# First full raw-semaphore version of the gated cross-attention plus shared and routed expert kernel, with hardware loops on all five engines

A Trainium2 kernel in raw Bass, reviewed for correctness before it was run.

## The reference

~~~python
import numpy as np
import jax
import jax.numpy as jnp
def _softmax(x, axis=-1):
    return jax.nn.softmax(x, axis=axis)
def _gelu(x):
    return jax.nn.gelu(x, approximate=True)
def _silu(x):
    return jax.nn.silu(x)
def _sigmoid(x):
    return jax.nn.sigmoid(x)
def _layernorm(x, axis=-1, eps=1e-05):
    m = jnp.mean(x, axis=axis, keepdims=True)
    v = jnp.var(x, axis=axis, keepdims=True)
    return (x - m) / jnp.sqrt(v + eps)
def _scatter_add(tgt, idx, src, axis=0):
    return tgt.at[idx].add(src)
def _segment_sum(src, seg, n):
    return jax.ops.segment_sum(src, seg, n)
kernel_name = 'mk_flamingo_gated_d1_seqx_r4_1da69b'
def setup_inputs(seed: int=0):
    np.random.seed(seed)
    _w = jnp.asarray
    def _rec_inputs():
        import jax
        import jax.numpy as jnp
        _rk = jax.random.key(seed)
        x = -7.109e-05 + 0.9999 * jax.random.normal(jax.random.fold_in(_rk, 1), (4, 512, 512), jnp.float32)
        _lenS = 512 - jax.random.randint(jax.random.fold_in(_rk, 7), (4,), 0, max(1, 512 // 4) + 1, jnp.int32)
        _lenS2 = 512 - jax.random.randint(jax.random.fold_in(_rk, 8), (4,), 0, max(1, 512 // 4) + 1, jnp.int32)
        _ctx_512P = jax.random.normal(jax.random.fold_in(_rk, 11), (4, 16, 128), jnp.float32)
        _ctx_512c = jax.random.dirichlet(jax.random.fold_in(_rk, 511), 0.3 * jnp.ones((16,), jnp.float32), (4, 512))
        _ctx_512t = jnp.einsum('bsk,bkd->bsd', _ctx_512c, _ctx_512P)
        _ctx_512t = _ctx_512t * jax.lax.rsqrt(jnp.mean(jnp.square(_ctx_512t)) + 1e-12) * 0.953939
        ctx_512 = 2.81802e-05 + 1.00001 * (_ctx_512t + 0.3 * jax.random.normal(jax.random.fold_in(_rk, 611), (4, 512, 128), jnp.float32))
        _g = jax.random.normal(jax.random.fold_in(_rk, 9001), (2, 1), jnp.float32)
        _g = jnp.sign(_g) * jnp.maximum(jnp.abs(_g), 1.0) + (_g == 0) * 1.0
        g_xattn = _g[0]
        g_ffn = _g[1]
        return (x, ctx_512, g_xattn, g_ffn)
    x, ctx_512, g_xattn, g_ffn = _rec_inputs()
    def _L0_xattn_setup():
        import jax, jax.numpy as jnp
        import numpy as np
        EPS = 1e-06
        IMAGE_DIMS = 512
        key = jax.random.key(seed)
        k1, k2, k3 = jax.random.split(key, 3)
        B, I, J, D = (16, 512, 512, 128)
        p = jax.random.normal(k1, (B, I, J), dtype=jnp.float32)
        k_v = jax.random.normal(k2, (B, J, D), dtype=jnp.float32)
        W_k = jax.random.normal(k3, (D, D), dtype=jnp.float32) * (1.0 / np.sqrt(D))
        b_k = jnp.zeros((D,), dtype=jnp.float32)
        ln_gamma = jnp.ones((J,), dtype=jnp.float32)
        ln_beta = jnp.zeros((J,), dtype=jnp.float32)
        return {'p': p, 'k_v': k_v, 'W_k': W_k, 'b_k': b_k, 'ln_gamma': ln_gamma, 'ln_beta': ln_beta}
    _L0_xattn_all = _L0_xattn_setup()
    _L0_xattn_in = {k: v for k, v in _L0_xattn_all.items() if k in ('W_k', 'b_k', 'ln_gamma', 'ln_beta')}
    del _L0_xattn_all
    def _L0_ffn_setup():
        import jax, jax.numpy as jnp
        import numpy as np
        TOP_K = 2
        CAPACITY_FACTOR = 1.0
        def _ffn(x, w1, w2):
            h = x @ w1
            x1, x2 = jnp.split(h, 2, axis=-1)
            return x1 * jax.nn.silu(x2) @ w2
        key = jax.random.key(seed)
        ks = jax.random.split(key, 6)
        B, S, D, F, E_r, E_s = (4, 512, 512, 256, 7, 1)
        sc_in = 1.0 / np.sqrt(D)
        sc_mid = 1.0 / np.sqrt(F)
        return {'x': jax.random.normal(ks[0], (B, S, D), dtype=jnp.float32), 'gate_w': jax.random.normal(ks[1], (D, E_r), dtype=jnp.float32) * sc_in, 'expert_bias': jnp.zeros((E_r,), dtype=jnp.float32), 'shared_w1': jax.random.normal(ks[2], (E_s, D, 2 * F), dtype=jnp.float32) * sc_in, 'shared_w2': jax.random.normal(ks[3], (E_s, F, D), dtype=jnp.float32) * sc_mid, 'routed_w1': jax.random.normal(ks[4], (E_r, D, 2 * F), dtype=jnp.float32) * sc_in, 'routed_w2': jax.random.normal(ks[5], (E_r, F, D), dtype=jnp.float32) * sc_mid}
    _L0_ffn_all = _L0_ffn_setup()
    _L0_ffn_in = {k: v for k, v in _L0_ffn_all.items() if k in ('gate_w', 'expert_bias', 'shared_w1', 'shared_w2', 'routed_w1', 'routed_w2')}
    del _L0_ffn_all
    return {'x': x, 'ctx_512': ctx_512, 'g_xattn': g_xattn, 'g_ffn': g_ffn, 'L0_xattn_W_k': _L0_xattn_in['W_k'], 'L0_xattn_b_k': _L0_xattn_in['b_k'], 'L0_xattn_ln_gamma': _L0_xattn_in['ln_gamma'], 'L0_xattn_ln_beta': _L0_xattn_in['ln_beta'], 'L0_ffn_gate_w': _L0_ffn_in['gate_w'], 'L0_ffn_expert_bias': _L0_ffn_in['expert_bias'], 'L0_ffn_shared_w1': _L0_ffn_in['shared_w1'], 'L0_ffn_shared_w2': _L0_ffn_in['shared_w2'], 'L0_ffn_routed_w1': _L0_ffn_in['routed_w1'], 'L0_ffn_routed_w2': _L0_ffn_in['routed_w2']}
def reference(x, ctx_512, g_xattn, g_ffn, L0_xattn_W_k, L0_xattn_b_k, L0_xattn_ln_gamma, L0_xattn_ln_beta, L0_ffn_gate_w, L0_ffn_expert_bias, L0_ffn_shared_w1, L0_ffn_shared_w2, L0_ffn_routed_w1, L0_ffn_routed_w2):
    import jax
    import jax.numpy as jnp
    def _L0_xattn_ref(p, k_v, W_k, b_k, ln_gamma, ln_beta):
        import jax, jax.numpy as jnp
        import numpy as np
        EPS = 1e-06
        IMAGE_DIMS = 512
        kv = k_v @ W_k.T + b_k
        out = jnp.einsum('bij,bjd->bid', p, kv)
        scale = IMAGE_DIMS ** (-0.5)
        sim = jnp.einsum('bid,bjd->bij', out, kv) * scale
        mu = jnp.mean(sim, axis=-1, keepdims=True)
        var = jnp.var(sim, axis=-1, keepdims=True)
        sim = (sim - mu) * jax.lax.rsqrt(var + EPS) * ln_gamma + ln_beta
        attn = jax.nn.softmax(sim, axis=-1)
        return attn
    def _L0_ffn_ref(x, gate_w, expert_bias, shared_w1, shared_w2, routed_w1, routed_w2):
        import jax, jax.numpy as jnp
        import numpy as np
        TOP_K = 2
        CAPACITY_FACTOR = 1.0
        def _ffn(x, w1, w2):
            h = x @ w1
            x1, x2 = jnp.split(h, 2, axis=-1)
            return x1 * jax.nn.silu(x2) @ w2
        B, S, D = x.shape
        E_r = gate_w.shape[1]
        T = B * S
        capacity = max(1, int(CAPACITY_FACTOR * T / E_r))
        flat_x = x.reshape(T, D)
        shared_sum = jax.vmap(_ffn, in_axes=(None, 0, 0))(flat_x, shared_w1, shared_w2).sum(0)
        gate_logits = flat_x @ gate_w + expert_bias
        aff = jax.nn.sigmoid(gate_logits)
        _, topk_idx = jax.lax.top_k(aff, TOP_K)
        mask = (topk_idx[:, :, None] == jnp.arange(E_r)[None, None, :]).any(axis=1)
        score = jnp.where(mask, aff, -1.0).T
        _, sel_idx = jax.lax.top_k(score, capacity)
        kept = jnp.take_along_axis(mask.T, sel_idx, axis=1)
        w = jnp.where(kept, jnp.take_along_axis(aff.T, sel_idx, axis=1), 0.0)
        inp = flat_x[sel_idx]
        out = jax.vmap(_ffn)(inp, routed_w1, routed_w2)
        routed_sum = jnp.zeros_like(flat_x).at[sel_idx].add(out * w[:, :, None])
        return (shared_sum + routed_sum).reshape(B, S, D)
    x = x + jnp.tanh(g_xattn[0]) * _L0_xattn_ref(_layernorm(x, axis=-1), ctx_512, L0_xattn_W_k, L0_xattn_b_k, L0_xattn_ln_gamma, L0_xattn_ln_beta)
    x = x + jnp.tanh(g_ffn[0]) * _L0_ffn_ref(_layernorm(x, axis=-1), L0_ffn_gate_w, L0_ffn_expert_bias, L0_ffn_shared_w1, L0_ffn_shared_w2, L0_ffn_routed_w1, L0_ffn_routed_w2)
    return x
_drawn_inputs = setup_inputs
def setup_inputs(seed=0):
    import zlib
    import numpy as np
    out = dict(_drawn_inputs(seed))
    spreads = {'L0_xattn_b_k': (0.0, 2.0),
     'L0_xattn_ln_gamma': (1.0, 0.6),
     'L0_xattn_ln_beta': (0.0, 2.0),
     'L0_ffn_expert_bias': (0.0, 0.1)}
    factors = {'L0_xattn_W_k': 4.323}
    for name, (base, spread) in spreads.items():
        noise = np.random.default_rng([zlib.crc32(name.encode()), seed]).standard_normal(out[name].shape)
        drawn = base * np.exp(spread * noise) if base else spread * noise
        out[name] = jnp.asarray(drawn.astype(out[name].dtype))
    for name, factor in factors.items():
        out[name] = (out[name] * factor).astype(out[name].dtype)
    return out
~~~

## The kernel

A first version; none has passed the check yet.

The kernel computes both gated sublayers on one core with hand-placed semaphores. Attention for sequence b is interleaved with the shared expert of sequence b-1, so every engine stays busy. The input layernorm is folded into centred keys and a row scale. Routing picks the top two experts per token and finds each expert's capacity threshold with a 4-bit radix search on float bits. Matmul prefix sums give slots, and the routed experts run over gathered rows whose results are added into the output by indirect DMA.

~~~python
from contextlib import ExitStack
import numpy as np
import concourse.bass as bass
from concourse import mybir
F32 = mybir.dt.float32
F32R = mybir.dt.float32r
BF16 = mybir.dt.bfloat16
I32 = mybir.dt.int32
U32 = mybir.dt.uint32
ALU = mybir.AluOpType
ACT = mybir.ActivationFunctionType
AX = mybir.AxisListType
P = 128
NB = 4
S = 512
D = 512
C = 128
T = NB * S
TT = S // P
NT = T // P
KD = D // P
F = 256
E = 7
CAP = T // E
GE = -(-CAP // P)
GSZ = [min(P, CAP - g * P) for g in range(GE)]
SIM_SCALE2 = 512.0
EPS_SIM = 1e-6
EPS_LN = 1e-5
UNMASKED = -1e30
DIGIT = 4
ROUNDS = 32 // DIGIT
CAND = 2 ** DIGIT - 1
NV = 5
def build(nc, x, ctx_in, g_x, g_f, W_k, b_k, gamma, beta, gate_w, ebias, sw1, sw2, rw1, rw2, out):
    stack = ExitStack()
    with stack:
        def sb(name, shape, dt=F32):
            return stack.enter_context(nc.sbuf_tensor(name, shape, dt))
        def sem(name):
            return stack.enter_context(nc.semaphore(name))
        bank = [stack.enter_context(nc.psum_tensor(f"bank{i}", [P, 512], F32)) for i in range(8)]
        h_dram = nc.dram_tensor("h_rows", [T, D], F32, kind="Internal").ap()
        ident = sb("ident", [P, P])
        lower = sb("lower", [P, P], BF16)
        ones = sb("ones", [P, P], BF16)
        WkT = sb("WkT", [P, C])
        Wk_rows = sb("Wk_rows", [P, C])
        bk_col = sb("bk_col", [P, 1])
        gamma_b = sb("gamma_b", [P, S])
        beta_b = sb("beta_b", [P, S])
        gates = sb("gates", [P, 2])
        gt = sb("gt", [P, 2])
        gw = sb("gw", [P, KD, E])
        eb = sb("eb", [P, E])
        w1s = sb("w1s", [P, KD, 2 * F])
        w2s = sb("w2s", [P, 2, D])
        w1r = [sb(f"w1r{i}", [P, KD, 2 * F]) for i in range(2)]
        w2r = [sb(f"w2r{i}", [P, 2, D]) for i in range(2)]
        xs = sb("xs", [P, NT, D])
        ctxb = sb("ctxb", [P, TT, C])
        xb = sb("xb", [P, TT, D])
        ctxT = sb("ctxT", [P, S])
        kvT = sb("kvT", [P, S])
        kvsum = sb("kvsum", [P, 1])
        kvcT = sb("kvcT", [P, S])
        kvc = sb("kvc", [P, TT, C])
        xT = sb("xT", [P, TT, S])
        outT = sb("outT", [P, S])
        sq = sb("sq", [P, S])
        ssq = sb("ssq", [P, TT])
        bnx = sb("bnx", [P, TT, 6])
        mvx = sb("mvx", [P, TT, 2])
        vq = sb("vq", [P, TT])
        vs = sb("vs", [P, TT])
        rs = sb("rs", [P, TT])
        mhalf = sb("mhalf", [P, TT])
        prob = sb("prob", [P, TT, S])
        nmax = sb("nmax", [P, TT])
        esum = sb("esum", [P, TT])
        coef = sb("coef", [P, TT])
        bnh = sb("bnh", [P, TT, 6])
        mvh = sb("mvh", [P, TT, 2])
        vh = sb("vh", [P, TT])
        rh = sb("rh", [P, TT])
        h = sb("h", [P, TT, D])
        hT = sb("hT", [P, KD, S])
        th = sb("th", [P, 2, S])
        uu = sb("uu", [P, 2, S])
        gT = sb("gT", [P, 2, S])
        z = sb("z", [P, E, NT])
        zs = sb("zs", [P, E, NT])
        z2 = sb("z2", [P, E, NT])
        m1 = sb("m1", [P, NT])
        eq = sb("eq", [P, E, NT])
        key = sb("key", [P, E, NT])
        one1 = sb("one1", [P, E, NT])
        one2 = sb("one2", [P, E, NT])
        mask = sb("mask", [P, E, NT])
        pref = sb("pref", [P, E, 1])
        prefi = sb("prefi", [P, E, 1], I32)
        wt = sb("wt", [P, E, NT])
        thr = sb("thr", [P, E], I32)
        thrf = sb("thrf", [P, E], I32)
        digit = sb("digit", [P, CAND + 1], I32)
        digs = sb("digs", [P, ROUNDS, CAND + 1], I32)
        steps = sb("steps", [P, ROUNDS, CAND], I32)
        cand = sb("cand", [P, E, CAND], I32)
        fold = sb("fold", [P, E, CAND], I32)
        candf = sb("candf", [P, E, CAND], I32)
        hit = sb("hit", [P, E, CAND, NT], BF16)
        reach = sb("reach", [P, E, CAND], I32)
        dbits = sb("dbits", [P, E], I32)
        above = sb("above", [P, E, NT], BF16)
        tie = sb("tie", [P, E, NT], BF16)
        kept = sb("kept", [P, E, NT], BF16)
        tot = sb("tot", [P, E, NT])
        cum = sb("cum", [P, E, NT])
        rank = sb("rank", [P, E, NT])
        room = sb("room", [P, E])
        nofirst = sb("nofirst", [P, E, NT])
        slot = sb("slot", [P, E, NT], I32)
        slo = sb("slo", [P, E, NT], BF16)
        slf = sb("slf", [P, E, NT], I32)
        slg = sb("slg", [P, E, NT])
        iota_p = sb("iota_p", [P, P], BF16)
        iota_i = sb("iota_i", [P, P], I32)
        row_i = sb("row_i", [P, 1], I32)
        row_f = sb("row_f", [P, 1])
        tile_i = sb("tile_i", [P, NT], I32)
        tile_f = sb("tile_f", [P, NT])
        vals = sb("vals", [P, E, NT, NV])
        place = sb("place", [P, E, NT, GE * NV], BF16)
        ing = sb("ing", [P, E, NT])
        wrest = sb("wrest", [P, E, NT])
        wpart = sb("wpart", [P, E, NT], BF16)
        hot = sb("hot", [P, 2, NT, P], BF16)
        slots = sb("slots", [P, E, GE, NV])
        tokf = sb("tokf", [P, E * GE])
        tok = sb("tok", [P, E * GE], I32)
        wslot = sb("wslot", [P, E * GE])
        xg = [sb(f"xg{i}", [P, GE, D]) for i in range(2)]
        hgT = sb("hgT", [P, KD, CAP])
        yr = [sb(f"yr{i}", [P, GE, D]) for i in range(2)]
        block = stack.enter_context(nc.Block())
        ld_const = sem("ld_const")
        ld_ctx = sem("ld_ctx")
        ld_xb = sem("ld_xb")
        ld_x = [sem(f"ld_x{i}") for i in range(NB)]
        ld_sw = sem("ld_sw")
        ld_rw = [sem(f"ld_rw{i}") for i in range(2)]
        st_h = sem("st_h")
        st_out = sem("st_out")
        gath = [sem(f"gath{i}") for i in range(2)]
        scat = [sem(f"scat{i}") for i in range(2)]
        c_pool = sem("c_pool")
        c_dve = sem("c_dve")
        c_wk = sem("c_wk")
        c_wkT = sem("c_wkT")
        c_tanh = sem("c_tanh")
        p_ctxT, p_xT, p_kvT, p_kvc, p_outT, p_S = (sem(n) for n in
            ("p_ctxT", "p_xT", "p_kvT", "p_kvc", "p_outT", "p_S"))
        e_ctxT, e_xT, e_kvT, e_kvcT, e_kvc, e_outT = (sem(n) for n in
            ("e_ctxT", "e_xT", "e_kvT", "e_kvcT", "e_kvc", "e_outT"))
        e_ssq, e_vs, e_rs, e_scaled, e_logit, e_exp, e_x1, e_vh, e_rh, e_h = (sem(n) for n in
            ("e_ssq", "e_vs", "e_rs", "e_scaled", "e_logit", "e_exp", "e_x1", "e_vh", "e_rh", "e_h"))
        p_hT, p_gate, p_x2, p_x1, p_y = (sem(n) for n in ("p_hT", "p_gate", "p_x2", "p_x1", "p_y"))
        e_hT, e_z, e_th, e_u, e_g, e_y = (sem(n) for n in ("e_hT", "e_z", "e_th", "e_u", "e_g", "e_y"))
        r_sig, r_hit, r_cnt, r_tie, r_tieP, r_kept, r_keptP, r_hot, r_slot, r_idx = (sem(n) for n in
            ("r_sig", "r_hit", "r_cnt", "r_tie", "r_tieP", "r_kept", "r_keptP", "r_hot", "r_slot", "r_idx"))
        q_hgT, q_x2, q_x1, q_y = (sem(n) for n in ("q_hgT", "q_x2", "q_x1", "q_y"))
        f_hgT, f_th, f_u, f_g, f_y = (sem(n) for n in ("f_hgT", "f_th", "f_u", "f_g", "f_y"))
        def bc(ap, shape):
            return ap.broadcast_to(shape)
        counts = bank[7][:, 0:E * CAND]
        zps = bank[7][:, 0:TT * E].rearrange("p (t e) -> p t e", e=E)
        prefix_ps = bank[7][:, 128:128 + E * NT]
        above_ps = bank[6][:, 0:E * NT]
        total_ps = bank[7][:, 256:256 + E * NT]
        slots_ps = bank[7][:, 384:384 + E * GE * NV]
        @block.sync
        def _(sp):
            sp.dma_start(Wk_rows[:, :], W_k).then_inc(ld_const, 16)
            sp.dma_start(bk_col[:, :], b_k.rearrange("(p o) -> p o", o=1)).then_inc(ld_const, 16)
            sp.dma_start(ctxb[:, :, :], ctx_in[0].rearrange("(t p) c -> p t c", p=P)).then_inc(ld_ctx, 16)
            sp.dma_start(xb[:, :, :], x[0].rearrange("(t p) d -> p t d", p=P)).then_inc(ld_xb, 16)
            sp.dma_start(xs[:, 0:TT, :], x[0].rearrange("(t p) d -> p t d", p=P)).then_inc(ld_x[0], 16)
            sp.dma_start(gamma_b[:, :], gamma.rearrange("(o n) -> o n", o=1).broadcast_to([P, S])).then_inc(ld_const, 16)
            sp.dma_start(beta_b[:, :], beta.rearrange("(o n) -> o n", o=1).broadcast_to([P, S])).then_inc(ld_const, 16)
            sp.dma_start(gates[:, 0:1], g_x.rearrange("(o n) -> o n", o=1).broadcast_to([P, 1])).then_inc(ld_const, 16)
            sp.dma_start(gates[:, 1:2], g_f.rearrange("(o n) -> o n", o=1).broadcast_to([P, 1])).then_inc(ld_const, 16)
            sp.dma_start(eb[:, :], ebias.rearrange("(o n) -> o n", o=1).broadcast_to([P, E])).then_inc(ld_const, 16)
            sp.dma_start(gw[:, :, :], gate_w.rearrange("(k p) e -> p k e", p=P)).then_inc(ld_const, 16)
            for b in range(1, NB):
                sp.dma_start(xs[:, b * TT:(b + 1) * TT, :], x[b].rearrange("(t p) d -> p t d", p=P)).then_inc(ld_x[b], 16)
            sp.dma_start(w1s[:, :, :], sw1[0].rearrange("(k p) f -> p k f", p=P)).then_inc(ld_sw, 16)
            sp.dma_start(w2s[:, :, :], sw2[0].rearrange("(k p) d -> p k d", p=P)).then_inc(ld_sw, 16)
            for e in range(2):
                sp.dma_start(w1r[e][:, :, :], rw1[e].rearrange("(k p) f -> p k f", p=P)).then_inc(ld_rw[e], 16)
                sp.dma_start(w2r[e][:, :, :], rw2[e].rearrange("(k p) d -> p k d", p=P)).then_inc(ld_rw[e], 16)
            h_rows = h_dram.rearrange("(b t p) d -> b p t d", p=P, t=TT)
            out_rows = out.rearrange("b (t p) d -> b p t d", p=P)
            ctx_rows = ctx_in.rearrange("b (t p) c -> b p t c", p=P)
            x_rows = x.rearrange("b (t p) d -> b p t d", p=P)
            with sp.Fori(0, NB - 1) as b:
                sp.wait_ge(p_ctxT, b + 1)
                sp.dma_start(ctxb[:, :, :], ctx_rows[bass.ds(b + 1, 1), :, :, :].rearrange("o p t c -> (o p) t c")).then_inc(ld_ctx, 16)
                sp.wait_ge(p_xT, TT * b + TT)
                sp.dma_start(xb[:, :, :], x_rows[bass.ds(b + 1, 1), :, :, :].rearrange("o p t d -> (o p) t d")).then_inc(ld_xb, 16)
                sp.wait_ge(e_h, b + 1)
                sp.dma_start(h_rows[bass.ds(b, 1), :, :, :].rearrange("o p t d -> (o p) t d"), h[:, :, :]).then_inc(st_h, 16)
            sp.wait_ge(e_h, NB)
            sp.dma_start(h_rows[NB - 1], h[:, :, :]).then_inc(st_h, 16)
            with sp.Fori(0, NB) as b:
                sp.wait_ge(e_y, TT * b + TT)
                sp.dma_start(out_rows[bass.ds(b, 1), :, :, :].rearrange("o p t d -> (o p) t d"),
                             xs[:, bass.ds(b * TT, TT), :]).then_inc(st_out, 16)
            for e in range(2, E):
                sp.wait_ge(q_y, GE * (e - 1))
                sp.dma_start(w1r[e % 2][:, :, :], rw1[e].rearrange("(k p) f -> p k f", p=P)).then_inc(ld_rw[e % 2], 16)
                sp.dma_start(w2r[e % 2][:, :, :], rw2[e].rearrange("(k p) d -> p k d", p=P)).then_inc(ld_rw[e % 2], 16)
        @block.tensor
        def _(pe):
            def transpose(out_ap, in_ap, n=P):
                return nc.tensor.transpose(out_ap, in_ap, ident[0:n, 0:n])
            pe.wait_ge(c_pool, 4)
            pe.wait_ge(ld_const, 16 * 8)
            transpose(bank[7][:, 0:C], Wk_rows[:, :]).then_inc(c_wk, 1)
            pe.wait_ge(c_wkT, 1)
            def attention(b):
                later = not isinstance(b, int) or b > 0
                pe.wait_ge(ld_ctx, 16 * b + 16)
                if later:
                    pe.wait_ge(e_scaled, TT * b - 3)
                for t in range(TT):
                    last = transpose(bank[0][:, t * P:(t + 1) * P], ctxb[:, t, :])
                last.then_inc(p_ctxT, 1)
                def x_cols(j, bk):
                    for t in range(TT):
                        last = transpose(bank[bk][:, t * P:(t + 1) * P], xb[:, t, j * P:(j + 1) * P])
                    last.then_inc(p_xT, 1)
                if later:
                    pe.wait_ge(e_scaled, TT * b - 2)
                pe.wait_ge(ld_xb, 16 * b + 16)
                x_cols(0, 1)
                pe.wait_ge(e_ctxT, b + 1)
                if later:
                    pe.wait_ge(e_scaled, TT * b - 1)
                nc.tensor.matmul(bank[2][:, :], WkT[:, :], ctxT[:, :], start=True, stop=True).then_inc(p_kvT, 1)
                if later:
                    pe.wait_ge(e_scaled, TT * b)
                x_cols(1, 3)
                x_cols(2, 0)
                pe.wait_ge(e_kvcT, b + 1)
                pe.wait_ge(e_xT, TT * b + 1)
                for t in range(TT):
                    last = transpose(bank[1][:, t * C:(t + 1) * C], kvcT[:, t * P:(t + 1) * P])
                last.then_inc(p_kvc, 1)
                x_cols(3, 2)
                pe.wait_ge(e_kvc, b + 1)
                pe.wait_ge(e_xT, TT * b + 2)
                for j in range(TT):
                    if j >= 2:
                        pe.wait_ge(e_xT, TT * b + j + 1)
                    last = nc.tensor.matmul(bank[3][:, :], kvc[:, j, :], xT[:, j, :], start=j == 0, stop=j == TT - 1)
                last.then_inc(p_outT, 1)
                pe.wait_ge(e_outT, b + 1)
                for t in range(TT):
                    nc.tensor.matmul(bank[t][:, :], outT[:, t * P:(t + 1) * P], kvcT[:, :], start=True, stop=True).then_inc(p_S, 1)
            def shared(f):
                later = not isinstance(f, int) or f > 0
                pe.wait_ge(e_h, f + 1)
                for k in range(KD):
                    bk = 4 + k % 3
                    if k < 3 and later:
                        pe.wait_ge(e_y, TT * f - 2 + k)
                    if k == 3:
                        pe.wait_ge(e_hT, KD * f + 1)
                    for t in range(TT):
                        last = transpose(bank[bk][:, t * P:(t + 1) * P], h[:, t, k * P:(k + 1) * P])
                    last.then_inc(p_hT, 1)
                pe.wait_ge(e_hT, KD * f + KD)
                if later:
                    pe.wait_ge(e_z, f)
                for t in range(TT):
                    for k in range(KD):
                        last = nc.tensor.matmul(zps[:, t, :], hT[:, k, t * P:(t + 1) * P], gw[:, k, :],
                                                start=k == 0, stop=k == KD - 1)
                last.then_inc(p_gate, 1)
                if not later:
                    pe.wait_ge(ld_sw, 32)
                for half in range(2):
                    for part, (bk, done) in enumerate(((5 - half, p_x2), (6 - half, p_x1))):
                        if half == 1 and part == 1:
                            pe.wait_ge(e_u, 2 * f + 1)
                        col = (F if part == 0 else 0) + half * P
                        for k in range(KD):
                            last = nc.tensor.matmul(bank[bk][:, :], w1s[:, k, col:col + P], hT[:, k, :],
                                                    start=k == 0, stop=k == KD - 1)
                        last.then_inc(done, 1)
                pe.wait_ge(e_g, 2 * f + 2)
                for t in range(TT):
                    bk = (6, 4, 5, 6)[t]
                    if t == 3:
                        pe.wait_ge(e_y, TT * f + 1)
                    for k in range(2):
                        last = nc.tensor.matmul(bank[bk][:, :], gT[:, k, t * P:(t + 1) * P], w2s[:, k, :],
                                                start=k == 0, stop=k == 1)
                    last.then_inc(p_y, 1)
            attention(0)
            with pe.Fori(1, NB) as b:
                attention(b)
                shared(b - 1)
            shared(NB - 1)
            with pe.Fori(0, ROUNDS) as r:
                pe.wait_ge(r_hit, r + 1)
                for t in range(NT):
                    last = nc.tensor.matmul(counts, ones[:, :], hit[:, :, :, t], start=t == 0, stop=t == NT - 1)
                last.then_inc(r_cnt, 1)
            for given, flags, done in ((r_tie, tie, r_tieP), (r_kept, kept, r_keptP)):
                pe.wait_ge(given, 1)
                flat = flags[:, :, :].rearrange("p e t -> p (e t)")
                if flags is tie:
                    nc.tensor.matmul(above_ps, ones[:, :], above[:, :, :].rearrange("p e t -> p (e t)"), start=True, stop=True)
                nc.tensor.matmul(prefix_ps, lower[:, :], flat, start=True, stop=True)
                nc.tensor.matmul(total_ps, ones[:, :], flat, start=True, stop=True).then_inc(done, 1)
            for e in range(E):
                pe.wait_ge(r_hot, e + 1)
                for t in range(NT):
                    last = nc.tensor.matmul(slots_ps[:, e * GE * NV:(e + 1) * GE * NV], hot[:, e % 2, t, :], place[:, e, t, :],
                                            start=t == 0, stop=t == NT - 1)
                last.then_inc(r_slot, 1)
            def gathered(e, par):
                pe.wait_ge(gath[par], (e // 2 + 1) * 16 * GE if isinstance(e, int) else (e - par) * (8 * GE) + 16 * GE)
                later = not isinstance(e, int) or e > 0
                for k in range(KD):
                    if later:
                        pe.wait_ge(f_hgT, KD * e - KD + k + 1)
                    for g in range(GE):
                        last = transpose(bank[k][:, g * P:g * P + GSZ[g]], xg[par][0:GSZ[g], g, k * P:(k + 1) * P], GSZ[g])
                    last.then_inc(q_hgT, 1)
            def up(e, par):
                later = not isinstance(e, int) or e > 0
                pe.wait_ge(f_hgT, KD * e + KD)
                pe.wait_ge(ld_rw[par], 32 * (e // 2 + 1) if isinstance(e, int) else (e - par) * 16 + 32)
                for half in range(2):
                    for part, done in enumerate((q_x2, q_x1)):
                        bk = 2 * half + part
                        if later:
                            pe.wait_ge(f_y, GE * e - GE + bk + 1) if bk < GE else pe.wait_ge(f_g, 2 * e)
                        col = (F if part == 0 else 0) + half * P
                        for k in range(KD):
                            last = nc.tensor.matmul(bank[4 + bk][:, 0:CAP], w1r[par][:, k, col:col + P], hgT[:, k, :],
                                                    start=k == 0, stop=k == KD - 1)
                        last.then_inc(done, 1)
            def down(e, par):
                pe.wait_ge(f_g, 2 * e + 2)
                for g in range(GE):
                    for k in range(2):
                        last = nc.tensor.matmul(bank[4 + g][0:GSZ[g], :], gT[:, k, g * P:g * P + GSZ[g]], w2r[par][:, k, :],
                                                start=k == 0, stop=k == 1)
                    last.then_inc(q_y, 1)
            gathered(0, 0)
            pe.wait_ge(r_idx, 1)
            up(0, 0)
            with pe.Fori(1, E, 2) as e:
                gathered(e, 1)
                down(e - 1, 0)
                up(e, 1)
                gathered(e + 1, 0)
                down(e, 1)
                up(e + 1, 0)
            down(E - 1, 0)
        @block.scalar
        def _(act):
            act.wait_ge(ld_const, 16 * 8)
            nc.scalar.activation(gt[:, :], gates[:, :], ACT.Tanh).then_inc(c_tanh, 1)
            act.wait_ge(c_wk, 1)
            nc.scalar.activation(WkT[:, :], bank[7][:, 0:C], ACT.Copy).then_inc(c_wkT, 1)
            def attention_front(b):
                act.wait_ge(p_ctxT, b + 1)
                nc.scalar.activation(ctxT[:, :], bank[0][:, :], ACT.Copy).then_inc(e_ctxT, 1)
                act.wait_ge(p_kvT, b + 1)
                nc.scalar.activation(kvT[:, :], bank[2][:, :], ACT.Identity, bias=bk_col[:, 0:1],
                                     accum_out=kvsum[:, :]).then_inc(e_kvT, 1)
                act.wait_ge(p_kvc, b + 1)
                nc.scalar.activation(kvc[:, :, :].rearrange("p t c -> p (t c)"), bank[1][:, :], ACT.Copy).then_inc(e_kvc, 1)
                act.wait_ge(p_outT, b + 1)
                nc.scalar.activation(outT[:, :], bank[3][:, :], ACT.Copy).then_inc(e_outT, 1)
                for t in range(TT):
                    act.wait_ge(p_S, TT * b + t + 1)
                    nc.scalar.activation(sq[:, :], bank[t][:, :], ACT.Square, accum_out=ssq[:, t:t + 1]).then_inc(e_ssq, 1)
            def attention_exp(b):
                for t in range(TT):
                    act.wait_ge(e_logit, TT * b + t + 1)
                    nc.scalar.activation(prob[:, t, :], prob[:, t, :], ACT.Exp, bias=nmax[:, t:t + 1], scale=-1.0,
                                         accum_out=esum[:, t:t + 1]).then_inc(e_exp, 1)
            def shared(f):
                for k in range(KD):
                    act.wait_ge(p_hT, KD * f + k + 1)
                    nc.scalar.activation(hT[:, k, :], bank[4 + k % 3][:, :], ACT.Copy).then_inc(e_hT, 1)
                for half in range(2):
                    act.wait_ge(p_x2, 2 * f + half + 1)
                    nc.scalar.activation(th[:, half, :], bank[5 - half][:, :], ACT.Tanh, scale=0.5).then_inc(e_th, 1)
            attention_front(0)
            attention_exp(0)
            with act.Fori(1, NB) as b:
                attention_front(b)
                attention_exp(b)
                shared(b - 1)
            shared(NB - 1)
            act.wait_ge(e_z, NB)
            nc.scalar.activation(wt[:, :, :].rearrange("p e t -> p (e t)"), z[:, :, :].rearrange("p e t -> p (e t)"),
                                 ACT.Tanh, scale=0.5).then_inc(r_sig, 1)
            def gathered(e):
                for k in range(KD):
                    act.wait_ge(q_hgT, KD * e + k + 1)
                    nc.scalar.activation(hgT[:, k, :], bank[k][:, 0:CAP], ACT.Copy).then_inc(f_hgT, 1)
            def gate(e):
                for half in range(2):
                    act.wait_ge(q_x2, 2 * e + half + 1)
                    nc.scalar.activation(th[:, half, 0:CAP], bank[4 + 2 * half][:, 0:CAP], ACT.Tanh, scale=0.5).then_inc(f_th, 1)
            def scaled(e, par):
                if isinstance(e, int):
                    if e >= 2:
                        act.wait_ge(scat[par], 16 * GE * (e // 2))
                else:
                    act.wait_ge(scat[par], (e - par) * (8 * GE))
                for g in range(GE):
                    act.wait_ge(q_y, GE * e + g + 1)
                    w = wslot[0:GSZ[g], e * GE + g:e * GE + g + 1] if isinstance(e, int) else wslot[0:GSZ[g], bass.ds(e * GE + g, 1)]
                    nc.scalar.activation(yr[par][0:GSZ[g], g, :], bank[4 + g][0:GSZ[g], :], ACT.Copy, scale=w).then_inc(f_y, 1)
            act.wait_ge(r_idx, 1)
            gathered(0)
            gate(0)
            gathered(1)
            scaled(0, 0)
            gate(1)
            gathered(2)
            scaled(1, 1)
            gate(2)
            with act.Fori(3, E, 2) as e:
                gathered(e)
                scaled(e - 1, 0)
                gate(e)
                gathered(e + 1)
                scaled(e, 1)
                gate(e + 1)
            scaled(E - 1, 0)
        @block.gpsimd
        def _(pool):
            nc.gpsimd.memset(ident[:, :], 0.0)
            nc.gpsimd.memset(ones[:, :], 1.0).then_inc(c_pool, 1)
            nc.gpsimd.memset(mhalf[:, :], -0.5).then_inc(c_pool, 1)
            nc.gpsimd.drain()
            nc.gpsimd.affine_select(out=ident[:, :], in_=ident[:, :], compare_op=ALU.not_equal, fill=1.0, base=0,
                                    pattern=[[-1, P]], channel_multiplier=1).then_inc(c_pool, 1)
            nc.gpsimd.affine_select(out=lower[:, :], in_=ones[:, :], compare_op=ALU.is_gt, fill=0.0, base=0,
                                    pattern=[[1, P]], channel_multiplier=-1).then_inc(c_pool, 1)
            nc.gpsimd.iota(prefi[:, :, 0], [[-1, E]], base=E, channel_multiplier=0).then_inc(c_pool, 1)
            nc.gpsimd.iota(iota_i[:, :], [[1, P]], base=0, channel_multiplier=0).then_inc(c_pool, 1)
            nc.gpsimd.iota(row_i[:, :], [[0, 1]], base=0, channel_multiplier=1).then_inc(c_pool, 1)
            nc.gpsimd.iota(tile_i[:, :], [[1, NT]], base=0, channel_multiplier=0).then_inc(c_pool, 1)
            nc.gpsimd.iota(digit[:, :], [[1, CAND + 1]], base=0, channel_multiplier=0).then_inc(c_pool, 1)
            with pool.Fori(0, NB) as b:
                pool.wait_ge(e_vs, b + 1)
                nc.gpsimd.tensor_tensor(rs[:, :], vs[:, :], mhalf[:, :], ALU.pow).then_inc(e_rs, 1)
                pool.wait_ge(e_vh, b + 1)
                nc.gpsimd.tensor_tensor(rh[:, :], vh[:, :], mhalf[:, :], ALU.pow).then_inc(e_rh, 1)
            pool.wait_ge(st_h, 16 * NB)
            pool.wait_ge(r_idx, 1)
            def gather(e):
                for g in range(GE):
                    nc.gpsimd.indirect_dma_start(
                        xg[e % 2][0:GSZ[g], g, :], None, h_dram,
                        bass.IndirectOffsetOnAxis(ap=tok[0:GSZ[g], e * GE + g:e * GE + g + 1].bitcast(U32), axis=0),
                        bounds_check=T - 1).then_inc(gath[e % 2], 16)
            rows = out.rearrange("b s d -> (b s) d")
            gather(0)
            gather(1)
            pool.wait_ge(st_out, 16 * NB)
            for e in range(E):
                if e >= 1:
                    pool.wait_ge(scat[(e - 1) % 2], 16 * GE * ((e - 1) // 2 + 1))
                pool.wait_ge(f_y, GE * (e + 1))
                for g in range(GE):
                    nc.gpsimd.indirect_dma_start(
                        rows, bass.IndirectOffsetOnAxis(ap=tok[0:GSZ[g], e * GE + g:e * GE + g + 1].bitcast(U32), axis=0),
                        yr[e % 2][0:GSZ[g], g, :], None, bounds_check=T - 1, compute_op=ALU.add).then_inc(scat[e % 2], 16)
                if e + 2 < E:
                    gather(e + 2)
            for i in range(2):
                pool.wait_ge(scat[i], 16 * GE * len(range(i, E, 2)))
        @block.vector
        def _(dve):
            v = nc.vector
            def settle():
                return v.drain()
            dve.wait_ge(c_pool, 9)
            v.tensor_copy(pref[:, :, :], prefi[:, :, :])
            v.tensor_copy(iota_p[:, :], iota_i[:, :])
            v.tensor_copy(row_f[:, :], row_i[:, :])
            v.tensor_copy(tile_f[:, :], tile_i[:, :])
            v.memset(nofirst[:, :, :], 1.0)
            v.memset(thr[:, :], -2 ** 31)
            for r in range(ROUNDS):
                v.tensor_scalar(digs[:, r, :], digit[:, :], 32 - DIGIT * (r + 1), None, ALU.logical_shift_left)
            settle()
            v.memset(nofirst[:, :, 0:1], 0.0)
            v.tensor_tensor(steps[:, :, :], digs[:, :, 1:], digs[:, :, 0:CAND], ALU.bitwise_xor)
            settle()
            def tile_of(t):
                return xs[:, t, :] if isinstance(t, int) else xs[:, bass.ds(t, 1), :].rearrange("p o d -> p (o d)")
            def attention_front(b):
                for t in range(TT):
                    v.bn_stats(bnx[:, t, :], tile_of(b * TT + t))
                settle()
                for t in range(TT):
                    v.bn_aggr(mvx[:, t, :], bnx[:, t, :])
                for j, bk in enumerate((1, 3)):
                    dve.wait_ge(p_xT, TT * b + j + 1)
                    v.tensor_copy(xT[:, j, :], bank[bk][:, :]).then_inc(e_xT, 1)
                dve.wait_ge(e_kvT, b + 1)
                v.tensor_scalar(kvsum[:, :], kvsum[:, :], 1.0 / S, None, ALU.mult)
                settle()
                v.tensor_scalar(kvcT[:, :], kvT[:, :], kvsum[:, 0:1], None, ALU.subtract).then_inc(e_kvcT, 1)
                for j, bk in ((2, 0), (3, 2)):
                    dve.wait_ge(p_xT, TT * b + j + 1)
                    v.tensor_copy(xT[:, j, :], bank[bk][:, :]).then_inc(e_xT, 1)
                v.tensor_scalar(vq[:, :], mvx[:, :, 1], EPS_LN, EPS_SIM * SIM_SCALE2, ALU.add, ALU.mult)
                settle()
                dve.wait_ge(e_ssq, TT * b + TT)
                v.scalar_tensor_tensor(vs[:, :], ssq[:, :], 1.0 / S, vq[:, :], ALU.mult, ALU.add).then_inc(e_vs, 1)
            def attention_back(b):
                dve.wait_ge(e_rs, b + 1)
                for t in range(TT):
                    v.scalar_tensor_tensor(prob[:, t, :], bank[t][:, :], rs[:, t:t + 1], gamma_b[:, :],
                                           ALU.mult, ALU.mult).then_inc(e_scaled, 1)
                settle()
                for t in range(TT):
                    v.tensor_tensor_reduce(out=prob[:, t, :], in0=prob[:, t, :], in1=beta_b[:, :], scale=-1.0,
                                           scalar=3.0e38, op0=ALU.add, op1=ALU.min,
                                           accum_out=nmax[:, t:t + 1]).then_inc(e_logit, 1)
                dve.wait_ge(e_exp, TT * b + TT)
                v.reciprocal(coef[:, :], esum[:, :])
                settle()
                v.tensor_scalar(coef[:, :], coef[:, :], gt[:, 0:1], None, ALU.mult)
                settle()
                for t in range(TT):
                    v.scalar_tensor_tensor(tile_of(b * TT + t), prob[:, t, :], coef[:, t:t + 1], tile_of(b * TT + t),
                                           ALU.mult, ALU.add)
                settle()
                for t in range(TT):
                    v.bn_stats(bnh[:, t, :], tile_of(b * TT + t))
                settle()
                for t in range(TT):
                    v.bn_aggr(mvh[:, t, :], bnh[:, t, :])
                settle()
                v.tensor_scalar(vh[:, :], mvh[:, :, 1], EPS_LN, None, ALU.add).then_inc(e_vh, 1)
                dve.wait_ge(e_rh, b + 1)
                if not isinstance(b, int) or b > 0:
                    dve.wait_ge(p_hT, KD * b)
                    dve.wait_ge(st_h, 16 * b)
                for t in range(TT):
                    last = v.tensor_scalar(h[:, t, :], tile_of(b * TT + t), mvh[:, t, 0:1], rh[:, t:t + 1],
                                           ALU.subtract, ALU.mult)
                last.then_inc(e_h, 1)
            def shared(f):
                dve.wait_ge(p_gate, f + 1)
                zt = z[:, :, f * TT:(f + 1) * TT] if isinstance(f, int) else z[:, :, bass.ds(f * TT, TT)]
                v.tensor_tensor(zt.rearrange("p e t -> p t e"), zps, bc(eb[:, :].unsqueeze(1), [P, TT, E]), ALU.add).then_inc(e_z, 1)
                for half in range(2):
                    dve.wait_ge(e_th, 2 * f + half + 1)
                    v.scalar_tensor_tensor(uu[:, half, :], th[:, half, :], 1.0, bank[5 - half][:, :], ALU.add, ALU.mult).then_inc(e_u, 1)
                    settle()
                    dve.wait_ge(p_x1, 2 * f + half + 1)
                    v.scalar_tensor_tensor(gT[:, half, :], uu[:, half, :], 0.5, bank[6 - half][:, :], ALU.mult, ALU.mult).then_inc(e_g, 1)
                for t in range(TT):
                    dve.wait_ge(p_y, TT * f + t + 1)
                    v.scalar_tensor_tensor(tile_of(f * TT + t), bank[(6, 4, 5, 6)[t]][:, :], gt[:, 1:2], tile_of(f * TT + t),
                                           ALU.mult, ALU.add).then_inc(e_y, 1)
            dve.wait_ge(ld_const, 16 * 8)
            dve.wait_ge(c_tanh, 1)
            dve.wait_ge(ld_x[0], 16)
            attention_front(0)
            attention_back(0)
            for b in range(1, NB):
                dve.wait_ge(ld_x[b], 16)
            with dve.Fori(1, NB) as b:
                attention_front(b)
                attention_back(b)
                shared(b - 1)
            shared(NB - 1)
            def per_token(ap):
                return bc(ap.unsqueeze(1), [P, E, NT])
            def choose(src, one):
                v.tensor_reduce(m1[:, :], src[:, :, :].rearrange("p e t -> p t e"), AX.X, ALU.max)
                settle()
                v.tensor_tensor(eq[:, :, :], src[:, :, :], per_token(m1[:, :]), ALU.is_equal)
                settle()
                v.tensor_tensor(key[:, :, :], eq[:, :, :], bc(pref[:, :, :], [P, E, NT]), ALU.mult)
                settle()
                v.tensor_reduce(m1[:, :], key[:, :, :].rearrange("p e t -> p t e"), AX.X, ALU.max)
                settle()
                v.tensor_tensor(one[:, :, :], key[:, :, :], per_token(m1[:, :]), ALU.is_equal)
                settle()
            settle()
            choose(z, one1)
            v.scalar_tensor_tensor(z2[:, :, :], one1[:, :, :], -3.0e38, z[:, :, :], ALU.mult, ALU.add)
            settle()
            choose(z2, one2)
            v.tensor_tensor(mask[:, :, :], one1[:, :, :], one2[:, :, :], ALU.add)
            settle()
            v.tensor_tensor(zs[:, :, :], z[:, :, :], mask[:, :, :], ALU.mult)
            v.tensor_scalar(key[:, :, :], mask[:, :, :], -1.0, -UNMASKED, ALU.add, ALU.mult)
            settle()
            v.tensor_tensor(zs[:, :, :], zs[:, :, :], key[:, :, :], ALU.add)
            dve.wait_ge(r_sig, 1)
            v.tensor_scalar(wt[:, :, :], wt[:, :, :], 0.5, 0.5, ALU.mult, ALU.add)
            settle()
            v.scalar_tensor_tensor(wt[:, :, :], wt[:, :, :], gt[:, 1:2], mask[:, :, :], ALU.mult, ALU.mult)
            settle()
            def as_float(dst, tmp, src):
                v.tensor_scalar(tmp, src, 31, 0x7FFFFFFF, ALU.arith_shift_right, ALU.bitwise_and)
                settle()
                v.tensor_tensor(dst, src, tmp, ALU.bitwise_xor)
                settle()
            with dve.Fori(0, ROUNDS) as r:
                v.tensor_tensor(cand[:, :, :], bc(thr[:, :].unsqueeze(2), [P, E, CAND]),
                                bc(digs[:, bass.ds(r, 1), 1:], [P, E, CAND]), ALU.bitwise_xor)
                settle()
                as_float(candf[:, :, :], fold[:, :, :], cand[:, :, :])
                v.tensor_tensor(hit[:, :, :, :], bc(zs[:, :, :].unsqueeze(2), [P, E, CAND, NT]),
                                bc(candf[:, :, :].bitcast(F32).unsqueeze(3), [P, E, CAND, NT]), ALU.is_ge).then_inc(r_hit, 1)
                dve.wait_ge(r_cnt, r + 1)
                v.tensor_scalar(reach[:, :, :].rearrange("p e c -> p (e c)"), counts, float(CAP), -1.0, ALU.is_ge, ALU.mult)
                settle()
                v.tensor_tensor(reach[:, :, :], reach[:, :, :], bc(steps[:, bass.ds(r, 1), :], [P, E, CAND]), ALU.bitwise_and)
                settle()
                v.tensor_reduce(dbits[:, :], reach[:, :, :], AX.X, ALU.bitwise_xor)
                settle()
                v.tensor_tensor(thr[:, :], thr[:, :], dbits[:, :], ALU.bitwise_xor)
                settle()
            as_float(thrf[:, :], dbits[:, :], thr[:, :])
            def per_expert(ap):
                return bc(ap.unsqueeze(2), [P, E, NT])
            def flat(ap):
                return ap.rearrange("p e t -> p (e t)")
            def running(flags_total):
                v.tensor_copy(flat(tot[:, :, :]), flags_total)
                settle()
                v.tensor_tensor_scan(flat(cum[:, :, :]), flat(nofirst[:, :, :]), flat(tot[:, :, :]), 0.0, ALU.mult, ALU.add)
                settle()
                v.tensor_tensor(cum[:, :, :], cum[:, :, :], tot[:, :, :], ALU.subtract)
                settle()
                v.tensor_tensor(flat(rank[:, :, :]), flat(cum[:, :, :]), prefix_ps, ALU.add)
                settle()
            v.tensor_tensor(above[:, :, :], zs[:, :, :], per_expert(thrf[:, :].bitcast(F32)), ALU.is_gt)
            v.tensor_tensor(tie[:, :, :], zs[:, :, :], per_expert(thrf[:, :].bitcast(F32)), ALU.is_equal).then_inc(r_tie, 1)
            dve.wait_ge(r_tieP, 1)
            v.tensor_reduce(room[:, :], above_ps.rearrange("p (e t) -> p e t", t=NT), AX.X, ALU.add)
            settle()
            v.tensor_scalar(room[:, :], room[:, :], -1.0, float(CAP), ALU.mult, ALU.add)
            running(total_ps)
            v.tensor_tensor(key[:, :, :], rank[:, :, :], per_expert(room[:, :]), ALU.is_lt)
            settle()
            v.tensor_tensor(key[:, :, :], key[:, :, :], tie[:, :, :], ALU.mult)
            settle()
            v.tensor_tensor(kept[:, :, :], key[:, :, :], above[:, :, :], ALU.add).then_inc(r_kept, 1)
            v.tensor_copy(vals[:, :, :, 0], bc(tile_f[:, :].unsqueeze(1), [P, E, NT]))
            v.tensor_copy(vals[:, :, :, 1], bc(row_f[:, :].unsqueeze(2), [P, E, NT]))
            v.tensor_copy(wrest[:, :, :], wt[:, :, :])
            settle()
            for i in range(3):
                v.tensor_copy(wpart[:, :, :], wrest[:, :, :])
                settle()
                v.tensor_copy(vals[:, :, :, 2 + i], wpart[:, :, :])
                v.tensor_tensor(wrest[:, :, :], wrest[:, :, :], wpart[:, :, :], ALU.subtract)
                settle()
            dve.wait_ge(r_keptP, 1)
            running(total_ps)
            v.tensor_copy(slot[:, :, :], rank[:, :, :])
            settle()
            v.tensor_scalar(slf[:, :, :], slot[:, :, :], P - 1, None, ALU.bitwise_and)
            v.tensor_scalar(slot[:, :, :], slot[:, :, :], 7, None, ALU.logical_shift_right)
            settle()
            v.tensor_copy(slg[:, :, :], slot[:, :, :])
            v.scalar_tensor_tensor(key[:, :, :], slf[:, :, :], 1.0, kept[:, :, :], ALU.add, ALU.mult)
            settle()
            v.tensor_scalar(slo[:, :, :], key[:, :, :], -1.0, None, ALU.add)
            for g in range(GE):
                v.tensor_scalar(ing[:, :, :], slg[:, :, :], float(g), None, ALU.is_equal)
                settle()
                v.tensor_tensor(place[:, :, :, g * NV:(g + 1) * NV].rearrange("p e t n -> p (e t) n"),
                                vals[:, :, :, :].rearrange("p e t n -> p (e t) n"),
                                bc(flat(ing[:, :, :]).unsqueeze(2), [P, E * NT, NV]), ALU.mult)
                settle()
            for e in range(E):
                if e >= 2:
                    dve.wait_ge(r_slot, e - 1)
                v.tensor_tensor(hot[:, e % 2, :, :], bc(slo[:, e, :].unsqueeze(2), [P, NT, P]),
                                bc(iota_p[:, :].unsqueeze(1), [P, NT, P]), ALU.is_equal).then_inc(r_hot, 1)
            dve.wait_ge(r_slot, E)
            v.tensor_copy(slots[:, :, :, :].rearrange("p e g n -> p (e g n)"), slots_ps)
            settle()
            sl = slots[:, :, :, :].rearrange("p e g n -> p (e g) n")
            v.scalar_tensor_tensor(tokf[:, :], sl[:, :, 0], float(P), sl[:, :, 1], ALU.mult, ALU.add)
            v.tensor_reduce(wslot[:, :], sl[:, :, 2:NV], AX.X, ALU.add)
            settle()
            v.tensor_copy(tok[:, :], tokf[:, :]).then_inc(r_idx, 1)
            def gate(e):
                for half in range(2):
                    dve.wait_ge(f_th, 2 * e + half + 1)
                    v.scalar_tensor_tensor(uu[:, half, 0:CAP], th[:, half, 0:CAP], 1.0, bank[4 + 2 * half][:, 0:CAP],
                                           ALU.add, ALU.mult).then_inc(f_u, 1)
                    settle()
                    dve.wait_ge(q_x1, 2 * e + half + 1)
                    v.scalar_tensor_tensor(gT[:, half, 0:CAP], uu[:, half, 0:CAP], 0.5, bank[5 + 2 * half][:, 0:CAP],
                                           ALU.mult, ALU.mult).then_inc(f_g, 1)
            with dve.Fori(0, E) as e:
                gate(e)
_INS = ["x", "ctx_512", "g_xattn", "g_ffn", "L0_xattn_W_k", "L0_xattn_b_k", "L0_xattn_ln_gamma",
        "L0_xattn_ln_beta", "L0_ffn_gate_w", "L0_ffn_expert_bias", "L0_ffn_shared_w1",
        "L0_ffn_shared_w2", "L0_ffn_routed_w1", "L0_ffn_routed_w2"]
def kernel(**inputs):
    import concourse.bacc as bacc
    from concourse.bass_utils import run_bass_kernel_spmd
    nc = bacc.Bacc("TRN2", target_bir_lowering=False, num_devices=1)
    arrays, args = {}, []
    for name in _INS:
        a = np.ascontiguousarray(inputs[name])
        arrays[f"in_{name}"] = a
        args.append(nc.dram_tensor(f"in_{name}", a.shape, mybir.dt.from_np(a.dtype), kind="ExternalInput").ap())
    args.append(nc.dram_tensor("out_0", (NB, S, D), F32, kind="ExternalOutput").ap())
    build(nc, *args)
    r = run_bass_kernel_spmd(nc, [arrays], core_ids=[0])
    return r.results[0]["out_0"]
~~~

## The check

The check is the build for the chip, then a run in the instruction-level simulator with its race detector on. The run must end, and the outputs must be finite and agree with the reference within bounds. The ways it can end:

A. it passes
B. a data race: two accesses to the same memory (SBUF, PSUM or DRAM) that nothing orders, a PSUM bank conflict among them
C. a semaphore race: a wait that different increments can meet, or an increment or clear that is not ordered with a wait and can change what the wait sees
D. deadlock or hang: instructions wait on each other for ever, whether the build finds the cycle, the simulator stops, or the run times out
E. NaN or inf turns up in an output or on the way
F. wrong values: finite, but they differ from the reference by more than the check allows
G. a read of memory that was never written or still holds another tile's data, or an access out of bounds
H. the build refuses the kernel: no space, an operand or instruction that the hardware rules do not allow, or a check of the builder such as low-precision accumulation
I. the chip stops the program with an error

## The review, before the run

**Shared weights `w1s`, `w2s` (least trust).** SP writes them with two DMAs that increment `ld_sw`. PE reads them in `shared(f)`, as `w1s[:, k, col:col + P]` and `w2s[:, k, :]`. The only wait on `ld_sw` in the file is `if not later: pe.wait_ge(ld_sw, 32)`.

`later` is `not isinstance(f, int) or f > 0`. PE calls `shared` twice in the text:
- `shared(b - 1)` sits inside `pe.Fori(1, NB)`, where `b - 1` is a loop expression, so `later` is True.
- `shared(NB - 1)` passes the integer 3, so `later` is True.

No call passes integer 0, so the wait is never emitted. In `attention` the same idiom works, because `attention(0)` is called outside the loop.

No wait on `ld_sw` covers the load. `ld_x[3]` belongs to an earlier DMA and `st_h` to later ones. The Trainium skill's DMA page says that placing two DMAs on one queue does not order them and is not a substitute for waiting on the completion semaphore. The bytes have probably landed by then, so values may look right, but no wait on `ld_sw` orders the DMA write before the matmul read. A race detector may report it.

**Same cause, second effect.** On the loop's first trip f is 0, yet `pe.wait_ge(e_y, TT * f - 2 + k)` is emitted. The targets are -2, -1 and 0. With a signed comparison they pass. If the register is unsigned, or the builder checks the range, PE hangs or the build refuses before the weights are read.

**PSUM banks 0–3.** ctxT, x columns, kvT, kvc, outT and S reuse them. Waits `TT * b - 3` to `TT * b` on `e_scaled` free banks 0 to 3 in turn. DVE's scaling follows all four of ACT's Square reads through `e_ssq`. Safe.

**PSUM banks 4–7.** The y tiles use banks (6, 4, 5, 6), and `e_y` at 4f-2, 4f-1 and 4f frees banks 4, 5 and 6. `e_u` guards bank 5 for the second half. In the routed part, `f_y` frees banks 4–6 and `f_g` at 2e frees bank 7. Accumulation groups in bank 7 run one after another, so clearing written-bits harms no open sum. Safe.

**DMA counts.** `ld_const` has eight DMAs against a wait of 128. `gath` has 48 per expert, and the loop form `(e - par) * 24 + 48` gives 48, 96, 96 for e = 1, 2, 3. `ld_rw` reaches 128 at e = 6. `scat` ends at 192 and 144. Each wait needs the full sum of the DMAs in flight. Safe.

**Buffer reuse.** `h` waits for `p_hT` and `st_h`. `hgT` is protected by PE order, since `up(e-1)` precedes `gathered(e)`. `yr` waits on `scat`, and `hot` on `r_slot`. DVE read-after-write pairs have a drain between them. Safe.

**Deadlock, apart from the negative targets.** Transposes for b-1 need ACT's `hT` copies, which follow the exps of b. Those need only the early half of DVE's `attention_back(b)`. Routed order on PE, ACT and Pool also closes. Safe.

**Scatter.** Three accumulating scatters of one expert are in flight together, but their tokens are distinct. A detector that widens indirect writes to the whole tensor could object.

**Space and shapes.** About 200 KiB per partition of roughly 208 KiB usable, which the skill's SBUF page allows. `counts` is [128, 105] against a [128, 7, 15] moving operand. `(o p)` merges a size-one dim, and the `scale` pointer is indexed at run time. All depend on builder tolerance.

**Numerics.** Centring, the 512·eps term and tanh-based silu match the reference. Exactly 292 slots are filled per expert, and three bf16 parts carry the weight. Candidate thresholds stay finite. No uninitialised read was found.

A 2, B 62, C 2, D 12, E 1, F 3, G 3, H 14, I 1.
Forecast: B.

## The result

The version failed with a data race.

~~~text
RaceCondition: Single-core race (core 0)
WRITE(sq) without proper synchronization with prior op WRITE(sq) which is Activation instruction #7, but this WRITE is only synchronized with Activation instructions through #6.
Prior Instruction I-785 : ACT Activation wait:S[p_S]>=1 out=[dt.float32@sq_set:[[512, 128], [1, 512]], dt.float32@ssq_set:[[4, 128], [1, 1]]] in=[dt.float32@bank0_set:[[512, 128], [1, 512]], 0, 1, 0] func=ActivationFunctionType.Square  update:S[e_ssq]++1
Current Instruction I-787 : ACT Activation wait:S[p_S]>=2 out=[dt.float32@sq_set:[[512, 128], [1, 512]], dt.float32@ssq_set+1:[[4, 128], [1, 1]]] in=[dt.float32@bank1_set:[[512, 128], [1, 512]], 0, 1, 0] func=ActivationFunctionType.Square  update:S[e_ssq]++1
~~~

## The repair

A later version passed the same check. Against the failing version:

~~~diff
--- before.py
+++ after.py
@@ -67,7 +67,6 @@
         kvc = sb("kvc", [P, TT, C])
         xT = sb("xT", [P, TT, S])
         outT = sb("outT", [P, S])
-        sq = sb("sq", [P, S])
         ssq = sb("ssq", [P, TT])
         bnx = sb("bnx", [P, TT, 6])
         mvx = sb("mvx", [P, TT, 2])
@@ -212,7 +211,7 @@
             sp.wait_ge(e_h, NB)
             sp.dma_start(h_rows[NB - 1], h[:, :, :]).then_inc(st_h, 16)
             with sp.Fori(0, NB) as b:
-                sp.wait_ge(e_y, TT * b + TT)
+                sp.wait_ge(e_y, TT * b + 2 * TT)
                 sp.dma_start(out_rows[bass.ds(b, 1), :, :, :].rearrange("o p t d -> (o p) t d"),
                              xs[:, bass.ds(b * TT, TT), :]).then_inc(st_out, 16)
             for e in range(2, E):
@@ -268,27 +267,24 @@
                 for t in range(TT):
                     nc.tensor.matmul(bank[t][:, :], outT[:, t * P:(t + 1) * P], kvcT[:, :], start=True, stop=True).then_inc(p_S, 1)
             def shared(f):
-                later = not isinstance(f, int) or f > 0
                 pe.wait_ge(e_h, f + 1)
                 for k in range(KD):
                     bk = 4 + k % 3
-                    if k < 3 and later:
-                        pe.wait_ge(e_y, TT * f - 2 + k)
+                    if k < 3:
+                        pe.wait_ge(e_y, TT * f + 2 + k)
                     if k == 3:
                         pe.wait_ge(e_hT, KD * f + 1)
                     for t in range(TT):
                         last = transpose(bank[bk][:, t * P:(t + 1) * P], h[:, t, k * P:(k + 1) * P])
                     last.then_inc(p_hT, 1)
                 pe.wait_ge(e_hT, KD * f + KD)
-                if later:
-                    pe.wait_ge(e_z, f)
+                pe.wait_ge(e_z, f + 1)
                 for t in range(TT):
                     for k in range(KD):
                         last = nc.tensor.matmul(zps[:, t, :], hT[:, k, t * P:(t + 1) * P], gw[:, k, :],
                                                 start=k == 0, stop=k == KD - 1)
                 last.then_inc(p_gate, 1)
-                if not later:
-                    pe.wait_ge(ld_sw, 32)
+                pe.wait_ge(ld_sw, 32)
                 for half in range(2):
                     for part, (bk, done) in enumerate(((5 - half, p_x2), (6 - half, p_x1))):
                         if half == 1 and part == 1:
@@ -302,7 +298,7 @@
                 for t in range(TT):
                     bk = (6, 4, 5, 6)[t]
                     if t == 3:
-                        pe.wait_ge(e_y, TT * f + 1)
+                        pe.wait_ge(e_y, TT * f + TT + 1)
                     for k in range(2):
                         last = nc.tensor.matmul(bank[bk][:, :], gT[:, k, t * P:(t + 1) * P], w2s[:, k, :],
                                                 start=k == 0, stop=k == 1)
@@ -387,9 +383,11 @@
                 nc.scalar.activation(kvc[:, :, :].rearrange("p t c -> p (t c)"), bank[1][:, :], ACT.Copy).then_inc(e_kvc, 1)
                 act.wait_ge(p_outT, b + 1)
                 nc.scalar.activation(outT[:, :], bank[3][:, :], ACT.Copy).then_inc(e_outT, 1)
+                if not isinstance(b, int):
+                    act.wait_ge(e_h, b)
                 for t in range(TT):
                     act.wait_ge(p_S, TT * b + t + 1)
-                    nc.scalar.activation(sq[:, :], bank[t][:, :], ACT.Square, accum_out=ssq[:, t:t + 1]).then_inc(e_ssq, 1)
+                    nc.scalar.activation(prob[:, t, :], bank[t][:, :], ACT.Square, accum_out=ssq[:, t:t + 1]).then_inc(e_ssq, 1)
             def attention_exp(b):
                 for t in range(TT):
                     act.wait_ge(e_logit, TT * b + t + 1)
@@ -409,7 +407,7 @@
                 attention_exp(b)
                 shared(b - 1)
             shared(NB - 1)
-            act.wait_ge(e_z, NB)
+            act.wait_ge(e_z, NB + 1)
             nc.scalar.activation(wt[:, :, :].rearrange("p e t -> p (e t)"), z[:, :, :].rearrange("p e t -> p (e t)"),
                                  ACT.Tanh, scale=0.5).then_inc(r_sig, 1)
             def gathered(e):
@@ -496,6 +494,8 @@
             v = nc.vector
             def settle():
                 return v.drain()
+            v.sem_inc(e_y, TT)
+            v.sem_inc(e_z, 1)
             dve.wait_ge(c_pool, 9)
             v.tensor_copy(pref[:, :, :], prefi[:, :, :])
             v.tensor_copy(iota_p[:, :], iota_i[:, :])
~~~

## Which parts matter

Each of these was run through the same check:

- only the part of the repair at lines 275 to 284 (from `if k < 3 and later:`) of the failing version: failed with a data race, as before
- only the part of the repair at lines 290 to 291 (from `if not later:`) of the failing version: failed with a data race, as before
- only the part of the repair at lines 412 to 499 (from `act.wait_ge(e_z, NB)`) of the failing version: failed with a data race, as before
- the repair without its part at lines 70 to 70 (from `sq = sb("sq", [P, S])`) of the failing version: passed the check
- the repair without its part at lines 215 to 271 (from `sp.wait_ge(e_y, TT * b + TT)`) of the failing version: failed with a data race ("RaceCondition: Single-core race (core 0) / WRITE(xs) without proper synchronization with prior op READ(xs) that updates st_out to 48, but this WRITE only waited on st_out >= 0. The prior op is SDMA packets on HWDGE queue of SP (qSPDynamicHW) engines 0,1,2,3,4,5,6,7,8,9,10,11,12,13,14,15 (#32 on engine 0). / Prior Instruction I-125 :  SP DMACopy out=[dt.float32@out_0_set:R[SP_tmp_117][[512, 128], [65536, 4], [1, 512]], R64[SP_bcreg1_lo:SP_bcreg1_hi]] in=[dt.float32@xs_set:R[SP_tmp_123][[8192, 128], [512, 4], [1, 512]], R64[SP_bcreg1_lo:SP_bcreg1_hi]] queu")
- the repair without its part at lines 412 to 499 (from `act.wait_ge(e_z, NB)`) of the failing version: deadlocked ("DeadlockException: Deadlock detected! / simulate(): machine quiescent with 16 timeline(s) still parked — deadlock: /   core 0 I-1094: parked on SemWait { wait: SyncWait { sync_type: semaphore, id: 134, ant_name: Some("e_vs"), wait_mode: sem_ge_reg, wait_value: None, wait_reg: Some("Pool_tmp_1091") }, receive_overhead_ns: 35 }")

## Why

**The fault.** ScalarE runs four Square activations back to back, and all four write the same scratch tile:

- `act.wait_ge(p_S, TT * b + t + 1)`
- `nc.scalar.activation(sq[:, :], bank[t][:, :], ACT.Square, accum_out=ssq[:, t:t + 1]).then_inc(e_ssq, 1)`

The accumulator column `ssq[:, t:t + 1]` differs per `t`, but `sq[:, :]` does not. The only wait between two of these writes is on `p_S`, which PE increments. PE's four score matmuls wait once, on `e_outT`, and never on `e_ssq`. So `p_S` tells ScalarE nothing about its own previous Square.

**How the message comes about.** The ScalarE instructions in order are Tanh (1), the `WkT` copy (2), `ctxT` (3), `kvT` (4), `kvc` (5), `outT` (6) and the Square for t = 0 (7). The printed waits `p_S>=1` and `p_S>=2`, on bank0 and bank1, place the pair at t = 0 and t = 1 of `attention_front(0)`. PE's matmuls ran after `e_outT`, so waiting on `p_S` proves activation 6 complete and no more. That is the tool's "only synchronized with Activation instructions through #6", with the prior write being #7. By the code, the pairs t = 1, 2 and t = 2, 3 have the same shape. Squares of different trips are ordered, because DVE waits for all of `e_ssq` before the logits that ScalarE's Exp waits on.

**What removes it.** The Square now writes `prob[:, t, :]`, so the four writes touch four different slices. `act.wait_ge(e_h, b)` keeps trip b from overwriting `prob` before DVE's residual update of trip b-1 has read it. Within a trip, DVE writes `prob` only after all four `e_ssq` increments. This is a cure, since the four Squares no longer write the same bytes. This hunk was not run alone, and the repair was not run without it. It is identified by the message, as the only hunk that changes where the Square writes.

**What does not matter for this failure.** Deleting the allocation is cosmetic: the repair without it passed. The parts at 275 to 284, 290 to 291 and 412 to 499, each alone, still failed with a data race as before.

**The offset group.** The rest of the repair, apart from the `ld_sw` wait, seeds `e_y` with 4 and `e_z` with 1 and raises the waits to match. This removes targets such as `TT * f - 2 + k`, which is -2 at f = 0. These edits must go together.

- *SP wait left unshifted:* `e_h` = 4 already implies the updates of sequences 0 and 1. The store of sequence 2 then waits for 12, which is 4 seeded plus 8 real, so it can start before its own updates. Its `st_out` value is 16 × 3 = 48, as printed.
- *Seed left out:* in code order, PE's `shared(0)` waits for `e_y` to reach 2 before its transposes. DVE's `attention_back(1)` waits for `p_hT` to reach 4, ahead of the DVE `shared(0)` that increments `e_y`. PE waits for DVE and DVE for PE; Pool, parked on `e_vs`, is downstream of DVE.

**Not settled.** The unconditional `pe.wait_ge(ld_sw, 32)` was run alone and failed as before, and the repair was not run without it, so no run shows whether its absence would be reported. Nor does any run show what the negative targets would have done. The failing run stopped before `shared` was reached. Whether the Square hunk alone would pass is not run.

## On a chip

This race would probably do no harm to values: by the code nothing ever reads `sq`, and the sums go to separate columns of `ssq`, so the order in which the dead bytes land does not matter. The Trainium skill's PSUM page also calls ScalarE's queue strict FIFO, but nothing shown measures two overlapping ScalarE writes on silicon. This says nothing about the separate read of the shared weights.

## The review in hindsight

The letter was right, but the race named was another one. The review put its trust at stake on `w1s` and `w2s`, which PE reads later, in `shared`; the run stopped in the first sequence's attention. Adding the `ld_sw` wait alone still failed with a data race. The wait on `ld_sw` is indeed never emitted and the repair adds it, but no run shows the detector reporting its absence.

The sentence "DVE's scaling follows all four of ACT's Square reads through `e_ssq`. Safe." is right for the banks. What went wrong is that the review treated the Square as a reader of banks 0 to 3 and never asked where its main output goes. The buffer-reuse paragraph lists `h`, `hgT`, `yr` and `hot`, and `sq` appears nowhere. The next claim, "DVE read-after-write pairs have a drain between them", checked one engine and one kind of hazard.

The code showed the fault before any run. `sq` is declared as `[P, S]` with no `t` dimension and written in a loop over `t`. The only wait in that loop is on `p_S`, and PE never waits on `e_ssq`. The ScalarE block has no drain, while the VectorE block calls `settle()` throughout and the Pool block drains between its memset and `affine_select` on `ident`.

## What to carry to other kernels

In a hand-synchronised kernel, list every output of every instruction, including the throwaway main output of an op kept only for its accumulator. Two writes of the same SBUF bytes by ScalarE need a completion edge or separate bytes as far as this detector is concerned, even if nobody reads them. For each wait between them, ask which earlier instructions of that engine it proves complete; a semaphore from another engine covers, of these, only what that engine's earlier waits imply, directly or through further engines. When a semaphore is seeded with an offset, shift every wait on it in the same edit: leaving out one side gave a race in one run and a deadlock in another.
